# A change to a kernel

A Trainium2 kernel in raw Bass. Each change is traced through the code before it is run; then its result is given, and at the end why.

## The inputs

The reference program's inputs, by name, type and shape:

~~~text
r_dense_t: float32 [512, 256]
ids: int32 [512, 26]
tbl_0: float32 [1000, 64]
tbl_1: float32 [12500, 64]
tbl_2: float32 [1250, 64]
tbl_3: float32 [12500, 64]
tbl_4: float32 [12500, 64]
tbl_5: float32 [125000, 64]
tbl_6: float32 [1000, 64]
tbl_7: float32 [12500, 64]
tbl_8: float32 [1000, 64]
tbl_9: float32 [12500, 64]
tbl_10: float32 [125000, 64]
tbl_11: float32 [1250, 64]
tbl_12: float32 [1250, 64]
tbl_13: float32 [1250, 64]
tbl_14: float32 [1250, 64]
tbl_15: float32 [1000, 64]
tbl_16: float32 [1250, 64]
tbl_17: float32 [12500, 64]
tbl_18: float32 [1000, 64]
tbl_19: float32 [12500, 64]
tbl_20: float32 [12500, 64]
tbl_21: float32 [1000, 64]
tbl_22: float32 [1000, 64]
tbl_23: float32 [125000, 64]
tbl_24: float32 [1000, 64]
tbl_25: float32 [1250, 64]
W_top1: float32 [768, 512]
b_top1: float32 [512]
W_top2: float32 [512, 256]
b_top2: float32 [256]
W_top3: float32 [256, 1]
L0_rec_Wd: float32 [128, 256]
L0_rec_gd: float32 [128]
L0_rec_bd: float32 [128]
L0_rec_Ws: float32 [128, 64]
L0_rec_gs: float32 [128]
L0_rec_bs: float32 [128]
L0_rec_Wsi: float32 [32, 26]
L0_rec_gsi: float32 [32]
L0_rec_bsi: float32 [32]
L0_rec_Wl: float32 [512, 528]
L0_rec_gl: float32 [512]
L0_rec_bl: float32 [512]
~~~

## The kernel

This version passes the check below. Parts that the changes do not touch are left out, as marked.

~~~python
from contextlib import ExitStack
import numpy as np
import concourse.bass as bass
from concourse import mybir
ALU = mybir.AluOpType
ACT = mybir.ActivationFunctionType
AX = mybir.AxisListType
F32 = mybir.dt.float32
I32 = mybir.dt.int32
P = 128
BATCH = 512
TILES = BATCH // P
NT = 26
D = 64
E = 128
PROJ = 32
HALVES = 2
HALF = P // HALVES
GATHERS = HALF * NT // P
BLOCKS = 4
BS = HALF // BLOCKS
MB = HALVES * BS
COLS = BS * PROJ
SLOTS = PROJ + 2
ZC = PROJ + 1
DENSE = 256
DK = DENSE // P
MAXD = 512
DIMS = 384
ZK = DIMS // P
# ... lines 31 to 33 left out
PAIR_CHUNKS = 5
FEATS = PAIR_CHUNKS + 1
AUX = P - PROJ
SX, ONE = AUX - 2, AUX - 1
# ... lines 38 to 55 left out
def columns(widths):
    at, out = 0, {}
    for name, w in widths:
        out[name] = (at, at + w)
        at += w
    return out, at
VEC, VECS = columns([("gs", 1), ("gd", 1), ("bd", 1), ("gl", ZK), ("bl", ZK), ("b1", H1 // P), ("b2", H2 // P),
                     ("w3", H2 // P), ("gi", 5), ("bi", 5), ("gj", 5), ("bj", 5)])
CON, CONS = columns([("ident", P), ("centre", P), ("pick_i", 5 * PROJ), ("pick_j", 5 * PROJ), ("is_x", 5),
                     ("not_x", 5), ("spread", int(SPREAD_AT[-1]))])
def build(nc, table, ids, offsets, dense, consts, vecs, bs_row, wd_t, ws2, wsi_rep, wl_t, w1_t, w2_t, out):
    with ExitStack() as ctx:
        def sb(name, shape, dt=F32):
            return ctx.enter_context(nc.sbuf_tensor(name, shape, dt))
# ... lines 70 to 83 stand in the diff
        gram = sb("gram", [P, P])
        proj_w = sb("proj_w", [P, HALVES, E])
        wsi_raw = sb("wsi_raw", [P, GATHERS, PROJ])
        wsi_mean = sb("wsi_mean", [P, GATHERS])
# ... lines 88 to 94 stand in the diff
        wl = sb("wl", [P, FEATS, MAXD])
        w1 = sb("w1", [P, ZK + DK, H1])
        w2 = sb("w2", [P, H1 // P, H2])
        gj = sb("gj", [P, PAIR_CHUNKS])
        gj0 = sb("gj0", [P, PAIR_CHUNKS])
        bj = sb("bj", [P, PAIR_CHUNKS])
        gij = sb("gij", [P, PAIR_CHUNKS])
# ... lines 102 to 125 stand in the diff
        rstd_p = sb("rstd_p", [E, MB])
        terms = sb("terms", [E, 2, MB, SLOTS])
        pairs = sb("pairs", [P, ZC, PROJ])
        feats = sb("feats", [P, AUX + ZC * PROJ])
        packed = sb("packed", [P, 3, P])
# ... lines 131 to 137 stand in the diff
        h2_t = sb("h2_t", [P, H2 // P, P])
        y_row = sb("y_row", [1, BATCH])
        s_ids, s_con, s_vec, s_ws, s_wsi, s_bs, s_dense, s_wd, s_wl, s_w12, s_out = map(sem, (
# ... lines 141 to 146 stand in the diff
            "s_wsi_mean", "s_wsi_m", "s_wsi_c", "s_spread", "s_shift_ps", "s_shift"))
        s_pair_v, s_aux_ij, s_aux_w, s_wl_aux_ps, s_wl_aux, s_wl_g = map(sem, (
            "s_pair_v", "s_aux_ij", "s_aux_w", "s_wl_aux_ps", "s_wl_aux", "s_wl_g"))
        s_dt_ps, s_dt, s_x_ps, s_x_stats, s_x_mv, s_x_std, s_x_rstd, s_x_n, s_xt_ps, s_xt, s_xs_ps, s_xs = map(sem, (
            "s_dt_ps", "s_dt", "s_x_ps", "s_x_stats", "s_x_mv", "s_x_std", "s_x_rstd", "s_x_n", "s_xt_ps", "s_xt",
# ... lines 152 to 159 stand in the diff
            "s_feats", "s_ft_ps", "s_ft", "s_wide", "s_z_stats", "s_z_mv", "s_z_std", "s_z_rstd", "s_z_n", "s_zt_ps",
            "s_zt"))
        s_h1_ps, s_h1, s_h2_ps, s_h2, s_y_ps, s_y = map(sem, ("s_h1_ps", "s_h1", "s_h2_ps", "s_h2", "s_y_ps", "s_y"))
        def c(name):
            a, b = CON[name]
            return con[:, a:b]
        def v(name, k=0):
            a = VEC[name][0] + k
# ... lines 168 to 173 stand in the diff
            sp.dma_start(ids_raw[:], ids).then_inc(s_ids, 16)
            sp.dma_start(ids_off[:], offsets).then_inc(s_ids, 16)
            sp.dma_start(con[:], consts).then_inc(s_con, 16)
# ... lines 177 to 185 stand in the diff
            sp.wait_ge(s_y, TILES)
            sp.dma_start(out, y_row[:]).then_inc(s_out, 16)
# ... lines 188 to 195 stand in the diff
            pool.memset(feats[:, 0:SX], 0.0).then_inc(s_zeroed, 1)
            pool.memset(feats[:, ONE:ONE + 1], 1.0).then_inc(s_zeroed, 1)
            pool.memset(aux_w[:], 0.0).then_inc(s_zeroed, 1)
            pool.wait_ge(s_idx, 1)
            for t in range(TILES):
                for j in range(BLOCKS):
                    for i in new_gathers(j):
                        for h in range(HALVES):
                            at = (t * HALVES + h) * GATHERS + i
                            pool.indirect_dma_start(
                                emb[:, t, i, h * D:(h + 1) * D], None, table,
                                bass.IndirectOffsetOnAxis(ap=idx[:, at:at + 1], axis=0),
                            ).then_inc(s_rows[t * BLOCKS + j], 16)
        @block.tensor
        def _(pe):
            pe.wait_ge(s_con, 16)
            pe.wait_ge(s_ids_sum, 1)
            n = TILES * HALVES * GATHERS
            pe.transpose(turn_ps[:, 0:n], ids_sum[:], ident[0:n, 0:n]).then_inc(s_ids_t, 1)
            pe.wait_ge(s_ws, 16)
            pe.matmul(gram_ps[:, 0:P], c("centre"), ws_sb[:], start=True, stop=True).then_inc(s_ws_ps, 1)
# ... lines 217 to 262 stand in the diff
            def gram_rows(g):
                pe.wait_ge(s_emb_t, g + 1)
                if g == 0:
                    pe.wait_ge(s_gram, 2)
# ... lines 267 to 273 stand in the diff
                t, j = divmod(g, BLOCKS)
                pe.wait_ge(s_emb_n, g + 1)
# ... lines 276 to 282 stand in the diff
                    last = pe.matmul(spread_ps[:, lo * PROJ:(lo + n) * PROJ], emb_n[:, t % 2, i, :],
                                     spread[:, SPREAD_AT[k]:SPREAD_AT[k + 1], :], start=(k == mine[0]),
# ... lines 285 to 300 stand in the diff
                    q, b = divmod(m, MB // 4)
                    last = pe.matmul(pair_ps[PROJ * q:PROJ * (q + 1), b * ZC:(b + 1) * ZC],
                                     terms[:, g % 2, m, 2:SLOTS], terms[:, g % 2, m, 0:ZC], start=True, stop=True,
                                     tile_position=(0, PROJ * q))
# ... lines 305 to 312 stand in the diff
                    pe.wait_ge(s_packed, t + 1)
# ... lines 314 to 320 stand in the diff
                if t == 0:
                    pe.wait_ge(s_wl_g, PAIR_CHUNKS)
                    pe.wait_ge(s_wl_aux, 1)
                if t:
                    pe.wait_ge(s_h1, t)
                for k in range(FEATS):
                    last = pe.matmul(wide_ps[:], feats_t[:, k, :], wl[:, k, :], start=(k == 0), stop=(k == FEATS - 1))
# ... lines 328 to 335 stand in the diff
                if t == 0:
                    pe.wait_ge(s_w12, 32)
                for m in range(H1 // P):
                    for k in range(ZK + DK):
                        rhs = z_t[:, k, :] if k < ZK else dense_t[:, t, k - ZK, :]
                        last = pe.matmul(wide_ps[:, m * P:(m + 1) * P], w1[:, k, m * P:(m + 1) * P], rhs,
                                         start=(k == 0), stop=(k == ZK + DK - 1))
# ... lines 343 to 423 stand in the diff
                    act.wait_ge(s_rstd_e, g)
                n = HALVES * len(new_gathers(g % BLOCKS))
                act.activation(std_e[:, 0:n], var_c[:, 0:n], ACT.Sqrt, bias=eps[:]).then_inc(s_std_e, 1)
            def proj_std(g):
                act.wait_ge(s_var_p, g + 1)
                if g:
                    act.wait_ge(s_rstd_p, g)
# ... lines 431 to 444 stand in the diff
                if j == 0 and t:
                    act.wait_ge(s_feats, t)
                n = MB // 4
                act.copy(pairs[:, :, j * n:(j + 1) * n].rearrange("p j b -> p b j"),
                         pair_ps[:, 0:n * ZC].rearrange("p (b j) -> p b j", j=ZC)).then_inc(s_pairs, 1)
            def pack_pairs(t):
# ... lines 451 to 453 left out
                grid = feats[:, P:AUX + ZC * PROJ].rearrange("b (j i) -> b j i", i=PROJ)
                act.copy(packed[:, 0, :].rearrange("b (j i) -> b j i", i=16), grid[:, 8:16, 8:24])
                act.copy(packed[:, 1, :].rearrange("b (j i) -> b j i", i=16), grid[:, 16:24, 16:32])
                act.copy(packed[:, 2, :].rearrange("b (a j i) -> b a j i", a=2, i=8),
                         grid[:, 8:, 24:32].rearrange("b (a j) i -> b a j i", j=8)[:, 0::2]).then_inc(s_packed, 1)
            def copy_feats(t, part):
                act.wait_ge(s_ft_ps, 2 * t + part + 1)
# ... lines 461 to 474 stand in the diff
                act.wait_ge(s_h1_ps, t + 1)
                if t:
                    act.wait_ge(s_h2_ps, t)
                for m in range(H1 // P):
                    last = act.activation(h1_t[:, m, :], wide_ps[:, m * P:(m + 1) * P], ACT.Relu, bias=v("b1", m))
                last.then_inc(s_h1, 1)
            def relu2(t):
                act.wait_ge(s_h2_ps, t + 1)
# ... lines 483 to 527 stand in the diff
            dve.tensor_copy(idx[:], turn_ps[:, 0:TILES * HALVES * GATHERS]).then_inc(s_idx, 1)
            dve.wait_ge(s_vec, 16)
            dve.wait_ge(s_ws_c, 1)
            dve.tensor_scalar(ws_cg[:], ws_c[:], v("gs"), None, ALU.mult).then_inc(s_ws_cg, 1)
            dve.wait_ge(s_wsi, 16)
            dve.tensor_reduce(wsi_mean[:], wsi_raw[:], AX.X, ALU.add).then_inc(s_wsi_mean, 1)
            dve.wait_ge(s_wsi_mean, 1)
            dve.tensor_scalar(wsi_m[:], wsi_mean[:], 1.0 / PROJ, None, ALU.mult).then_inc(s_wsi_m, 1)
            dve.wait_ge(s_wsi_m, 1)
            dve.tensor_tensor(wsi_c[:], wsi_raw[:], wsi_m[:].unsqueeze(2).to_broadcast([P, GATHERS, PROJ]),
                              ALU.subtract).then_inc(s_wsi_c, 1)
            dve.wait_ge(s_con, 16)
            dve.wait_ge(s_wsi_c, 1)
            for k, (_, i, _, n) in enumerate(SPREADS):
                mask = c("spread")[:, SPREAD_AT[k]:SPREAD_AT[k + 1]]
# ... lines 543 to 587 stand in the diff
                w = len(rows)
                e = emb[:, t, rows[0]:rows[0] + w, :]
                dve.wait_ge(s_gram_rows, g + 1)
                dve.tensor_tensor(prod[:, 0:w * P].rearrange("p (i c) -> p i c", c=P),
                                  gram_ps[:, 0:w * P].rearrange("p (i c) -> p i c", c=P), e, ALU.mult)\
                   .then_inc(s_prod, 1)
                dve.wait_ge(s_prod, g + 1)
                dve.tensor_reduce(var_e[:, 0:2 * w], prod[:, 0:w * P].rearrange("p (n d) -> p n d", d=D), AX.X,
                                  ALU.add).then_inc(s_var_e, 1)
# ... lines 597 to 600 left out
            def normalise_rows(g):
                t, j = divmod(g, BLOCKS)
# ... lines 603 to 606 left out
                dve.reciprocal(rstd_e[:, 0:2 * w], std_e[:, 0:2 * w]).then_inc(s_rstd_e, 1)
                dve.wait_ge(s_rstd_e, g + 1)
                if t >= 2:
                    dve.wait_ge(s_spread_ps, (t - 1) * BLOCKS)
                dve.tensor_tensor(emb_n[:, t % 2, rows[0]:rows[0] + w, :].rearrange("p i (h d) -> p (i h) d", d=D),
# ... lines 612 to 637 stand in the diff
                    dve.wait_ge(s_ft_ps, 2 * t)
                dve.tensor_copy(feats[:, SX:SX + 1], x_sum[:, t:t + 1])
                dve.transpose(feats[:, AUX:AUX + ZC * PROJ], pairs[:].rearrange("p j b -> p (j b)")).then_inc(s_feats, 1)
            def normalise_z(t):
                dve.wait_ge(s_wide, t + 1)
                dve.bn_stats(z_stats[:], wide_ps[:]).then_inc(s_z_stats, 1)
                dve.wait_ge(s_z_stats, t + 1)
# ... lines 645 to 669 stand in the diff
    get = {k: np.asarray(a) for k, a in inputs.items() if not k.startswith("tbl_")}
    a = {"table": np.concatenate(tables, axis=0)}
    first = np.concatenate([[0], np.cumsum([x.shape[0] for x in tables])])[:NT]
    n = TILES * HALVES * GATHERS
    a["ids"] = get["ids"].reshape(n, P)
    a["offsets"] = np.tile(first, BATCH).reshape(n, P).astype(np.float32)
    a["dense"] = get["r_dense_t"].reshape(TILES, 2, BLOCKS, 2, 8, DENSE).transpose(0, 1, 3, 2, 4, 5)\
        .reshape(TILES, P, DENSE)
    a["wd_t"] = get["L0_rec_Wd"].T
    a["ws2"] = np.concatenate([get["L0_rec_Ws"]] * 2, axis=1)
    a["wsi_rep"] = np.tile(get["L0_rec_Wsi"].T, (HALF, 1)).reshape(GATHERS, P, PROJ)
    a["bs_row"] = get["L0_rec_bs"].reshape(1, E)
    chunks = pair_chunks()
    wl_t = get["L0_rec_Wl"].T
    packed = np.zeros((PAIR_CHUNKS, P, MAXD), np.float32)
    con = np.zeros((P, CONS), np.float32)
    vec = np.zeros((P, VECS), np.float32)
    def cols(name, k=0, w=1):
        return slice(CON[name][0] + k * w, CON[name][0] + (k + 1) * w)
# ... lines 689 to 698 left out
        for name, src, at in (("gi", "gsi", i), ("bi", "bsi", i), ("gj", "gsi", np.maximum(j - 1, 0)),
                              ("bj", "bsi", np.maximum(j - 1, 0))):
# ... lines 701 to 708 left out
    for name, src, w in (("gs", "L0_rec_gs", 1), ("gd", "L0_rec_gd", 1), ("bd", "L0_rec_bd", 1),
                         ("gl", "L0_rec_gl", ZK), ("bl", "L0_rec_bl", ZK), ("b1", "b_top1", H1 // P),
                         ("b2", "b_top2", H2 // P), ("w3", "W_top3", H2 // P)):
# ... lines 712 to 732 left out
~~~

## The check

Each version is built for the chip and then run in the instruction-level simulator with its race detector on. The run must end, and the outputs must be finite and agree with the reference within bounds. A version can fail by a data race, a semaphore race, a deadlock, NaN or inf, wrong values, a read of memory that it has not written, or a refusal by the build. The simulator fills memory that was never written with NaN and refuses most reads of bytes that still belong to an earlier tile.

## Change 1, to the kernel above

~~~diff
--- before.py
+++ after.py
@@ -70,14 +70,14 @@
         def sem(name):
             return ctx.enter_context(nc.semaphore(name))
         banks = [ctx.enter_context(nc.psum_tensor(f"bank{i}", [P, 512], F32)) for i in range(8)]
-        turn_ps, gram_ps, spread_ps, proj_a_ps, proj_b_ps, pair_ps, wide_ps, misc_ps = banks
+        turn_ps, gram_ps, spread_ps, wide_ps, pair_ps = banks[0:3] + banks[6:8]
+        proj_ps = banks[3:6]
         con = sb("con", [P, CONS])
         vec = sb("vec", [P, VECS])
         ids_raw = sb("ids_raw", [TILES * HALVES * GATHERS, P], I32)
         ids_off = sb("ids_off", [TILES * HALVES * GATHERS, P])
         ids_sum = sb("ids_sum", [TILES * HALVES * GATHERS, P])
         idx = sb("idx", [P, TILES * HALVES * GATHERS], I32)
-        bs_b = sb("bs_b", [NT, E])
         ws_sb = sb("ws_sb", [E, 2 * D])
         ws_c = sb("ws_c", [E, 2 * D])
         ws_cg = sb("ws_cg", [E, 2 * D])
@@ -88,7 +88,6 @@
         wsi_m = sb("wsi_m", [P, GATHERS])
         wsi_c = sb("wsi_c", [P, GATHERS, PROJ])
         spread = sb("spread", [P, int(SPREAD_AT[-1]), PROJ])
-        shift = sb("shift", [E, PROJ])
         wd = sb("wd", [P, DK, E])
         dense_sb = sb("dense_sb", [P, TILES, DENSE])
         dense_t = sb("dense_t", [P, TILES, DK, P])
@@ -102,24 +101,24 @@
         aux_w = sb("aux_w", [P, PAIR_CHUNKS, P])
         aux_i = sb("aux_i", [P, PAIR_CHUNKS, PROJ])
         aux_j = sb("aux_j", [P, PAIR_CHUNKS, PROJ])
-        ones = sb("ones", [P, 2])
+        ones = sb("ones", [P, P])
         eps = sb("eps", [P, 1])
-        x_stats = sb("x_stats", [P, 6])
-        x_mv = sb("x_mv", [P, 2])
-        x_rstd = sb("x_rstd", [P, 2])
-        x_n = sb("x_n", [P, E])
+        x_stats = sb("x_stats", [P, TILES, 6])
+        x_mv = sb("x_mv", [P, TILES, 2])
+        x_std = sb("x_std", [P, TILES])
+        x_rstd = sb("x_rstd", [P, TILES])
+        x_n = sb("x_n", [P, TILES, E])
         x_t = sb("x_t", [E, TILES, P])
         x_sum = sb("x_sum", [P, TILES])
         emb = sb("emb", [P, TILES, GATHERS, HALVES * D])
-        emb_t = sb("emb_t", [P, 4 * P])
+        emb_t = sb("emb_t", [P, 2, 4 * P])
         prod = sb("prod", [P, 4 * P])
         var_e = sb("var_e", [P, 8])
         var_c = sb("var_c", [P, 8])
         std_e = sb("std_e", [P, 8])
         rstd_e = sb("rstd_e", [P, 8])
         emb_n = sb("emb_n", [P, 2, GATHERS, HALVES * D])
-        spr = sb("spr", [P, COLS])
-        y1 = sb("y1", [E, MB, PROJ])
+        spr = sb("spr", [P, 2, HALVES, COLS])
         sq = sb("sq", [E, MB, PROJ])
         var_p = sb("var_p", [E, MB])
         std_p = sb("std_p", [E, MB])
@@ -131,7 +130,8 @@
         feats_t = sb("feats_t", [P, FEATS, P])
         z_stats = sb("z_stats", [P, 6])
         z_mv = sb("z_mv", [P, 2])
-        z_rstd = sb("z_rstd", [P, 2])
+        z_std_sb = sb("z_std_sb", [P, 1])
+        z_rstd = sb("z_rstd", [P, 1])
         z_n = sb("z_n", [P, DIMS])
         z_t = sb("z_t", [P, ZK, P])
         h1_t = sb("h1_t", [P, H1 // P, P])
@@ -141,6 +141,7 @@
             "s_ids", "s_con", "s_vec", "s_ws", "s_wsi", "s_bs", "s_dense", "s_wd", "s_wl", "s_w12", "s_out"))
         s_rows = [sem(f"s_rows{g}") for g in range(TILES * BLOCKS)]
         s_ids_sum, s_ids_t, s_idx = map(sem, ("s_ids_sum", "s_ids_t", "s_idx"))
+        s_zeroed_w = sem("s_zeroed_w")
         s_zeroed, s_ws_ps, s_ws_c, s_gram_ps, s_gram = map(sem, ("s_zeroed", "s_ws_ps", "s_ws_c", "s_gram_ps", "s_gram"))
         s_ws_cg, s_proj_ps, s_proj_w = map(sem, ("s_ws_cg", "s_proj_ps", "s_proj_w"))
         s_wsi_mean, s_wsi_m, s_wsi_c, s_spread, s_shift_ps, s_shift = map(sem, (
@@ -152,8 +153,8 @@
             "s_xs_ps", "s_xs"))
         s_turn, s_emb_t, s_gram_rows, s_prod, s_var_e, s_var_c, s_std_e, s_rstd_e, s_emb_n = map(sem, (
             "s_turn", "s_emb_t", "s_gram_rows", "s_prod", "s_var_e", "s_var_c", "s_std_e", "s_rstd_e", "s_emb_n"))
-        s_spread_ps, s_spr, s_proj, s_y1, s_sq, s_var_p, s_std_p, s_rstd_p, s_terms, s_pair_ps, s_pairs = map(sem, (
-            "s_spread_ps", "s_spr", "s_proj", "s_y1", "s_sq", "s_var_p", "s_std_p", "s_rstd_p", "s_terms",
+        s_spread_ps, s_spr, s_proj, s_sq, s_var_p, s_std_p, s_rstd_p, s_terms, s_pair_ps, s_pairs = map(sem, (
+            "s_spread_ps", "s_spr", "s_proj", "s_sq", "s_var_p", "s_std_p", "s_rstd_p", "s_terms",
             "s_pair_ps", "s_pairs"))
         s_packed = sem("s_packed")
         s_feats, s_ft_ps, s_ft, s_wide, s_z_stats, s_z_mv, s_z_std, s_z_rstd, s_z_n, s_zt_ps, s_zt = map(sem, (
@@ -168,6 +169,8 @@
             return vec[:, a:a + 1]
         ident = c("ident")
         BLOCKS_ALL = TILES * BLOCKS
+        FINISH = BLOCKS - 1 + 4
+        LAST = BLOCKS * (TILES - 1) + FINISH + 3
         block = ctx.enter_context(nc.Block())
         @block.sync
         def _(sp):
@@ -177,9 +180,11 @@
             sp.dma_start(ws_sb[:], ws2).then_inc(s_ws, 16)
             sp.dma_start(wsi_raw[:], wsi_rep.rearrange("i p c -> p i c")).then_inc(s_wsi, 16)
             sp.dma_start(vec[:], vecs).then_inc(s_vec, 16)
-            sp.dma_start(bs_b[:], bs_row.to_broadcast([NT, E])).then_inc(s_bs, 16)
             sp.dma_start(dense_sb[:], dense.rearrange("t p c -> p t c")).then_inc(s_dense, 16)
             sp.dma_start(wd[:], wd_t.rearrange("(k p) e -> p k e", p=P)).then_inc(s_wd, 16)
+            sp.wait_ge(s_zeroed_w, 4)
+            sp.dma_start(proj_w[D:D + 1, 0, :], bs_row).then_inc(s_bs, 16)
+            sp.dma_start(proj_w[0:1, 1, :], bs_row).then_inc(s_bs, 16)
             sp.dma_start(wl[:, 0:PAIR_CHUNKS, :], wl_t.rearrange("(k p) o -> p k o", p=P)).then_inc(s_wl, 16)
             sp.dma_start(w1[:], w1_t.rearrange("(k p) o -> p k o", p=P)).then_inc(s_w12, 16)
             sp.dma_start(w2[:], w2_t.rearrange("(k p) o -> p k o", p=P)).then_inc(s_w12, 16)
@@ -188,8 +193,6 @@
             sp.wait_ge(s_out, 16)
         @block.gpsimd
         def _(pool):
-            pool.memset(gram[:], 0.0).then_inc(s_zeroed, 1)
-            pool.memset(proj_w[:], 0.0).then_inc(s_zeroed, 1)
             pool.memset(ones[:], 1.0).then_inc(s_zeroed, 1)
             pool.memset(eps[:], EPS).then_inc(s_zeroed, 1)
             pool.memset(terms[:, :, :, 0:1], 1.0).then_inc(s_zeroed, 1)
@@ -217,46 +220,60 @@
             pe.wait_ge(s_ws_c, 1)
             pe.matmul(spread_ps[:, 0:P], ws_c[:], ws_c[:], start=True, stop=True).then_inc(s_gram_ps, 1)
             pe.wait_ge(s_ws_cg, 1)
-            pe.transpose(proj_a_ps[:, 0:P], ws_cg[:], ident).then_inc(s_proj_ps, 1)
-            pe.wait_ge(s_bs, 16)
+            pe.transpose(proj_ps[0][:, 0:P], ws_cg[:], ident).then_inc(s_proj_ps, 1)
+            pe.wait_ge(s_zeroed, 6)
             pe.wait_ge(s_wsi_c, 1)
-            pe.matmul(proj_b_ps[:, 0:PROJ], bs_b[:], wsi_c[0:NT, 0, :], start=True, stop=True).then_inc(s_shift_ps, 1)
+            pe.matmul(pair_ps[:, 0:PROJ], ones[0:NT, :], wsi_c[0:NT, 0, :], start=True, stop=True)\
+              .then_inc(s_shift_ps, 1)
             pe.wait_ge(s_dense, 16)
+            pe.wait_ge(s_proj_w, HALVES)
+            for t in range(TILES):
+                bank, at = proj_ps[1 + t // 2], (t % 2) * DK * P
+                for k in range(DK):
+                    last = pe.transpose(bank[:, at + k * P:at + (k + 1) * P], dense_sb[:, t, k * P:(k + 1) * P], ident)
+                if t % 2:
+                    last.then_inc(s_dt_ps, 1)
             pe.wait_ge(s_wd, 16)
             for t in range(TILES):
-                if t:
-                    pe.wait_ge(s_dt, t)
+                if t % 2 == 0:
+                    pe.wait_ge(s_dt, t // 2 + 1)
                 for k in range(DK):
-                    last = pe.transpose(misc_ps[:, k * P:(k + 1) * P], dense_sb[:, t, k * P:(k + 1) * P], ident)
-                last.then_inc(s_dt_ps, 1)
-                pe.wait_ge(s_dt, t + 1)
-                if t:
-                    pe.wait_ge(s_x_n, t)
-                for k in range(DK):
-                    last = pe.matmul(wide_ps[:, 0:E], dense_t[:, t, k, :], wd[:, k, :],
+                    last = pe.matmul(proj_ps[0][:, t * P:(t + 1) * P], dense_t[:, t, k, :], wd[:, k, :],
                                      start=(k == 0), stop=(k == DK - 1))
-                last.then_inc(s_x_ps, 1)
+            last.then_inc(s_x_ps, 1)
+            for t in range(TILES):
                 pe.wait_ge(s_x_n, t + 1)
-                if t:
-                    pe.wait_ge(s_xt, t)
-                pe.transpose(pair_ps[:, 0:P], x_n[:], ident).then_inc(s_xt_ps, 1)
-                pe.wait_ge(s_xt, t + 1)
-                if t:
-                    pe.wait_ge(s_xs, t)
-                pe.matmul(wide_ps[:, E:E + 1], x_t[:, t, :], ones[:, 0:1], start=True, stop=True).then_inc(s_xs_ps, 1)
-            pe.wait_ge(s_wl, 16)
-            pe.wait_ge(s_aux_w, 3)
-            pe.wait_ge(s_xs, TILES)
-            for k in range(PAIR_CHUNKS):
-                last = pe.matmul(wide_ps[:], aux_w[:, k, :], wl[:, k, :], start=(k == 0), stop=(k == PAIR_CHUNKS - 1))
-            last.then_inc(s_wl_aux_ps, 1)
+                last = pe.transpose(wide_ps[:, t * P:(t + 1) * P], x_n[:, t, :], ident)
+            last.then_inc(s_xt_ps, 1)
+            def sum_x():
+                pe.wait_ge(s_xt, 1)
+                pe.wait_ge(s_shift, 1)
+                for t in range(TILES):
+                    last = pe.matmul(pair_ps[:, t:t + 1], x_t[:, t, :], ones[:, 0:1], start=True, stop=True)
+                last.then_inc(s_xs_ps, 1)
+            def aux_weights():
+                pe.wait_ge(s_wl, 16)
+                pe.wait_ge(s_aux_w, 3)
+                for k in range(PAIR_CHUNKS):
+                    last = pe.matmul(wide_ps[:], aux_w[:, k, :], wl[:, k, :], start=(k == 0),
+                                     stop=(k == PAIR_CHUNKS - 1))
+                last.then_inc(s_wl_aux_ps, 1)
+            def turn_free(g):
+                pe.wait_ge(s_emb_t, g)
+                t, j = divmod(g - 2 - FINISH, BLOCKS)
+                if t >= 0 and j == 0:
+                    pe.wait_ge(s_ft, 2 * (t + 1))
+                if t >= 0 and j == 2:
+                    pe.wait_ge(s_zt, t + 1)
+                if t >= 0 and j == 3:
+                    pe.wait_ge(s_y, t + 1)
             def turn(g):
                 t, j = divmod(g, BLOCKS)
                 pe.wait_ge(s_rows[g], 16 * HALVES * len(new_gathers(j)))
                 if g == 0:
                     pe.wait_ge(s_idx, 1)
                 if g:
-                    pe.wait_ge(s_emb_t, g)
+                    turn_free(g)
                 for n, i in enumerate(new_gathers(j)):
                     last = pe.transpose(turn_ps[:, n * P:(n + 1) * P], emb[:, t, i, :], ident)
                 last.then_inc(s_turn, 1)
@@ -267,7 +284,7 @@
                 if g:
                     pe.wait_ge(s_prod, g)
                 for n, _ in enumerate(new_gathers(g % BLOCKS)):
-                    last = pe.matmul(gram_ps[:, n * P:(n + 1) * P], emb_t[:, n * P:(n + 1) * P], gram[:],
+                    last = pe.matmul(gram_ps[:, n * P:(n + 1) * P], emb_t[:, g % 2, n * P:(n + 1) * P], gram[:],
                                      start=True, stop=True)
                 last.then_inc(s_gram_rows, 1)
             def spread_rows(g):
@@ -276,7 +293,7 @@
                 if g == 0:
                     pe.wait_ge(s_spread, len(SPREADS))
                 if g:
-                    pe.wait_ge(s_spr, g)
+                    pe.wait_ge(s_spr, HALVES * g)
                 mine = [k for k, s in enumerate(SPREADS) if s[0] == j]
                 for k in mine:
                     _, i, lo, n = SPREADS[k]
@@ -285,16 +302,21 @@
                                      stop=(k == mine[-1]), skip_group_check=True)
                 last.then_inc(s_spread_ps, 1)
             def project(g):
-                pe.wait_ge(s_spr, g + 1)
                 if g == 0:
-                    pe.wait_ge(s_proj_w, HALVES)
-                    pe.wait_ge(s_shift, 1)
-                if g:
-                    pe.wait_ge(s_y1, HALVES * g)
-                for h, bank in enumerate((proj_a_ps, proj_b_ps)):
-                    pe.matmul(bank[:], proj_w[:, h, :], spr[:], start=True, stop=True).then_inc(s_proj, 1)
+                    pe.wait_ge(s_bs, 32)
+                    pe.wait_ge(s_shift, 2 * HALVES)
+                    pe.wait_ge(s_x_n, TILES)
+                for h in range(HALVES):
+                    n = HALVES * g + h
+                    pe.wait_ge(s_spr, n + 1)
+                    if n >= 3:
+                        pe.wait_ge(s_terms, n - 2)
+                    pe.matmul(proj_ps[n % 3][:], proj_w[:, h, :], spr[:, g % 2, h, :], start=True, stop=True)\
+                      .then_inc(s_proj, 1)
             def pair(g):
-                pe.wait_ge(s_terms, g + 1)
+                pe.wait_ge(s_terms, HALVES * (g + 1))
+                if g == 0:
+                    pe.wait_ge(s_xs, 1)
                 if g:
                     pe.wait_ge(s_pairs, g)
                 for m in range(MB):
@@ -305,8 +327,8 @@
                 last.then_inc(s_pair_ps, 1)
             def turn_feats(t, part):
                 pe.wait_ge(s_feats, t + 1)
-                if part == 0 and t:
-                    pe.wait_ge(s_y, t)
+                if part == 0:
+                    pe.wait_ge(s_emb_t, min(4 * t + FINISH + 2, BLOCKS_ALL))
                 if part:
                     pe.wait_ge(s_ft, 2 * t + 1)
                 if part == 0:
@@ -314,7 +336,7 @@
                 parts = [feats[:, P:2 * P], feats[:, 2 * P:3 * P], packed[:, 0, :], packed[:, 1, :], packed[:, 2, :],
                          feats[:, 0:P]]
                 for n, k in enumerate((range(0, 4), range(4, FEATS))[part]):
-                    last = pe.transpose(misc_ps[:, n * P:(n + 1) * P], parts[k], ident)
+                    last = pe.transpose(turn_ps[:, n * P:(n + 1) * P], parts[k], ident)
                 last.then_inc(s_ft_ps, 1)
             def wide(t):
                 pe.wait_ge(s_ft, 2 * (t + 1))
@@ -328,8 +350,10 @@
                 last.then_inc(s_wide, 1)
             def turn_z(t):
                 pe.wait_ge(s_z_n, t + 1)
+                pe.wait_ge(s_emb_t, min(4 * t + FINISH + 4, BLOCKS_ALL))
+                pe.wait_ge(s_ft, 2 * (t + 1))
                 for k in range(ZK):
-                    last = pe.transpose(misc_ps[:, k * P:(k + 1) * P], z_n[:, k * P:(k + 1) * P], ident)
+                    last = pe.transpose(turn_ps[:, k * P:(k + 1) * P], z_n[:, k * P:(k + 1) * P], ident)
                 last.then_inc(s_zt_ps, 1)
             def layer1(t):
                 pe.wait_ge(s_zt, t + 1)
@@ -343,81 +367,97 @@
                 last.then_inc(s_h1_ps, 1)
             def layer2(t):
                 pe.wait_ge(s_h1, t + 1)
+                pe.wait_ge(s_emb_t, min(4 * t + FINISH + 5, BLOCKS_ALL))
+                pe.wait_ge(s_zt, t + 1)
                 for m in range(H2 // P):
                     for k in range(H1 // P):
-                        last = pe.matmul(misc_ps[:, m * P:(m + 1) * P], w2[:, k, m * P:(m + 1) * P], h1_t[:, k, :],
+                        last = pe.matmul(turn_ps[:, m * P:(m + 1) * P], w2[:, k, m * P:(m + 1) * P], h1_t[:, k, :],
                                          start=(k == 0), stop=(k == H1 // P - 1))
                 last.then_inc(s_h2_ps, 1)
             def layer3(t):
                 pe.wait_ge(s_h2, t + 1)
                 for k in range(H2 // P):
-                    last = pe.matmul(misc_ps[0:1, 2 * P:3 * P], v("w3", k), h2_t[:, k, :],
+                    last = pe.matmul(turn_ps[0:1, 2 * P:3 * P], v("w3", k), h2_t[:, k, :],
                                      start=(k == 0), stop=(k == H2 // P - 1))
                 last.then_inc(s_y_ps, 1)
-            for s in range(BLOCKS_ALL + 4):
-                t, j = divmod(s - 6, BLOCKS)
+            turn(0)
+            sum_x()
+            for s in range(LAST + 1):
+                t, j = divmod(s - FINISH, BLOCKS)
                 if s < BLOCKS_ALL:
-                    turn(s)
+                    gram_rows(s)
+                if s + 1 < BLOCKS_ALL:
+                    turn(s + 1)
+                if 0 <= s - 1 < BLOCKS_ALL:
+                    spread_rows(s - 1)
                 if t >= 0 and j == 0:
                     turn_feats(t, 0)
-                if t >= 0 and j == 1:
+                if t >= 0 and j == 2:
                     turn_z(t)
-                if 1 <= s <= BLOCKS_ALL:
-                    spread_rows(s - 1)
+                if t >= 0 and j == 3:
+                    layer2(t)
+                if 0 <= s - 2 < BLOCKS_ALL:
+                    project(s - 2)
+                if s == 3:
+                    aux_weights()
                 if t >= 0 and j == 0:
                     turn_feats(t, 1)
                 if t >= 0 and j == 1:
+                    wide(t)
+                if t >= 0 and j == 2:
                     layer1(t)
-                if s < BLOCKS_ALL:
-                    gram_rows(s)
-                if t >= 0 and j == 1:
-                    layer2(t)
-                if 1 <= s <= BLOCKS_ALL:
-                    project(s - 1)
-                if t >= 0 and j == 0:
-                    wide(t)
-                if t >= 0 and j == 1:
+                if t >= 0 and j == 3:
                     layer3(t)
-                if 2 <= s <= BLOCKS_ALL + 1:
-                    pair(s - 2)
+                if 0 <= s - 3 < BLOCKS_ALL:
+                    pair(s - 3)
         @block.scalar
         def _(act):
             act.wait_ge(s_ws_ps, 1)
             act.copy(ws_c[:], gram_ps[:, 0:P]).then_inc(s_ws_c, 1)
             act.wait_ge(s_gram_ps, 1)
-            act.wait_ge(s_zeroed, 8)
+            act.wait_ge(s_zeroed_w, 4)
             for h in range(HALVES):
                 a = slice(h * D, (h + 1) * D)
                 act.mul(gram[a, a], spread_ps[a, a], 1.0 / E).then_inc(s_gram, 1)
             act.wait_ge(s_proj_ps, 1)
             for h in range(HALVES):
                 a = slice(h * D, (h + 1) * D)
-                act.copy(proj_w[a, h, :], proj_a_ps[a, 0:E]).then_inc(s_proj_w, 1)
+                act.copy(proj_w[a, h, :], proj_ps[0][a, 0:E]).then_inc(s_proj_w, 1)
+            act.wait_ge(s_vec, 16)
+            for n in range(TILES // 2):
+                act.wait_ge(s_dt_ps, n + 1)
+                act.copy(dense_t[:, 2 * n:2 * n + 2, :, :],
+                         proj_ps[1 + n][:].rearrange("p (t k b) -> p t k b", t=2, k=DK)).then_inc(s_dt, 1)
             act.wait_ge(s_shift_ps, 1)
-            act.copy(shift[:], proj_b_ps[:, 0:PROJ]).then_inc(s_shift, 1)
-            act.wait_ge(s_vec, 16)
-            for t in range(TILES):
-                act.wait_ge(s_dt_ps, t + 1)
-                act.copy(dense_t[:, t, :, :], misc_ps[:, 0:DK * P].rearrange("p (k b) -> p k b", b=P)).then_inc(s_dt, 1)
-                act.wait_ge(s_x_mv, t + 1)
-                act.activation(x_rstd[:, 0:1], x_mv[:, 1:2], ACT.Sqrt, bias=eps[:]).then_inc(s_x_std, 1)
-                act.wait_ge(s_xt_ps, t + 1)
-                act.activation(x_t[:, t, :], pair_ps[:, 0:P], ACT.Identity, bias=v("bd"), scale=v("gd")).then_inc(s_xt, 1)
-                act.wait_ge(s_xs_ps, t + 1)
-                act.copy(x_sum[:, t:t + 1], wide_ps[:, E:E + 1]).then_inc(s_xs, 1)
-            act.wait_ge(s_wl_aux_ps, 1)
-            act.copy(wl[:, PAIR_CHUNKS, :], wide_ps[:]).then_inc(s_wl_aux, 1)
+            for h, row in enumerate((D, 0)):
+                for parity in range(2):
+                    act.copy(spr[row:row + 1, parity, h, :].rearrange("o (b p) -> o b p", p=PROJ),
+                             pair_ps[row:row + 1, 0:PROJ].unsqueeze(1).to_broadcast([1, BS, PROJ])).then_inc(s_shift, 1)
+            act.wait_ge(s_zeroed, 6)
+            act.wait_ge(s_x_mv, TILES)
+            act.activation(x_std[:], x_mv[:, :, 1], ACT.Sqrt, bias=eps[:]).then_inc(s_x_std, 1)
+            act.wait_ge(s_xt_ps, 1)
+            act.activation(x_t[:], wide_ps[:].rearrange("e (t b) -> e t b", b=P), ACT.Identity, bias=v("bd"),
+                           scale=v("gd")).then_inc(s_xt, 1)
+            def copy_sums():
+                act.wait_ge(s_xs_ps, 1)
+                act.copy(x_sum[:], pair_ps[:, 0:TILES]).then_inc(s_xs, 1)
+            def copy_aux():
+                act.wait_ge(s_wl_aux_ps, 1)
+                act.copy(wl[:, PAIR_CHUNKS, :], wide_ps[:]).then_inc(s_wl_aux, 1)
             def copy_turned(g):
                 act.wait_ge(s_turn, g + 1)
-                if g:
-                    act.wait_ge(s_gram_rows, g)
+                if g >= 2:
+                    act.wait_ge(s_gram_rows, g - 1)
                 n = len(new_gathers(g % BLOCKS)) * P
-                act.copy(emb_t[:, 0:n], turn_ps[:, 0:n]).then_inc(s_emb_t, 1)
+                act.copy(emb_t[:, g % 2, 0:n], turn_ps[:, 0:n]).then_inc(s_emb_t, 1)
             def copy_spread(g):
                 act.wait_ge(s_spread_ps, g + 1)
-                if g:
-                    act.wait_ge(s_proj, HALVES * g)
-                act.copy(spr[:], spread_ps[:]).then_inc(s_spr, 1)
+                if g >= 2:
+                    act.wait_ge(s_proj, HALVES * (g - 1))
+                for h in range(HALVES):
+                    a = slice(h * D, (h + 1) * D)
+                    act.copy(spr[a, g % 2, h, :], spread_ps[a, :]).then_inc(s_spr, 1)
             def row_std(g):
                 act.wait_ge(s_var_c, g + 1)
                 if g:
@@ -431,14 +471,16 @@
                 act.activation(std_p[:], var_p[:], ACT.Sqrt, bias=eps[:], scale=1.0 / PROJ).then_inc(s_std_p, 1)
             def z_std(t):
                 act.wait_ge(s_z_mv, t + 1)
-                act.activation(z_rstd[:, 0:1], z_mv[:, 1:2], ACT.Sqrt, bias=eps[:]).then_inc(s_z_std, 1)
+                act.activation(z_std_sb[:], z_mv[:, 1:2], ACT.Sqrt, bias=eps[:]).then_inc(s_z_std, 1)
             def squares(g):
                 if g:
                     act.wait_ge(s_var_p, g)
                 for h in range(HALVES):
-                    a = slice(h * BS, (h + 1) * BS)
-                    act.wait_ge(s_y1, HALVES * g + h + 1)
-                    act.activation(sq[:, a, :], y1[:, a, :], ACT.Square).then_inc(s_sq, 1)
+                    n = HALVES * g + h
+                    act.wait_ge(s_proj, n + 1)
+                    act.activation(sq[:, h * BS:(h + 1) * BS, :],
+                                   proj_ps[n % 3][:].rearrange("e (b p) -> e b p", p=PROJ), ACT.Square)\
+                       .then_inc(s_sq, 1)
             def copy_pairs(g):
                 t, j = divmod(g, BLOCKS)
                 act.wait_ge(s_pair_ps, g + 1)
@@ -461,14 +503,14 @@
                 if part == 0 and t:
                     act.wait_ge(s_wide, t)
                 a, b = ((0, 4), (4, FEATS))[part]
-                act.copy(feats_t[:, a:b, :], misc_ps[:, 0:(b - a) * P].rearrange("p (k b) -> p k b", b=P))\
+                act.copy(feats_t[:, a:b, :], turn_ps[:, 0:(b - a) * P].rearrange("p (k b) -> p k b", b=P))\
                    .then_inc(s_ft, 1)
             def scale_z(t):
                 act.wait_ge(s_zt_ps, t + 1)
                 if t:
                     act.wait_ge(s_h1_ps, t)
                 for k in range(ZK):
-                    last = act.activation(z_t[:, k, :], misc_ps[:, k * P:(k + 1) * P], ACT.Identity,
+                    last = act.activation(z_t[:, k, :], turn_ps[:, k * P:(k + 1) * P], ACT.Identity,
                                           bias=v("bl", k), scale=v("gl", k))
                 last.then_inc(s_zt, 1)
             def relu1(t):
@@ -483,45 +525,55 @@
                 if t:
                     act.wait_ge(s_y_ps, t)
                 for m in range(H2 // P):
-                    last = act.activation(h2_t[:, m, :], misc_ps[:, m * P:(m + 1) * P], ACT.Relu, bias=v("b2", m))
+                    last = act.activation(h2_t[:, m, :], turn_ps[:, m * P:(m + 1) * P], ACT.Relu, bias=v("b2", m))
                 last.then_inc(s_h2, 1)
             def copy_y(t):
                 act.wait_ge(s_y_ps, t + 1)
-                src = misc_ps[0:1, 2 * P:3 * P].rearrange("o (h q j b) -> o h j q b", h=2, q=2, j=BLOCKS)
+                src = turn_ps[0:1, 2 * P:3 * P].rearrange("o (h q j b) -> o h j q b", h=2, q=2, j=BLOCKS)
                 dst = y_row[0:1, t * P:(t + 1) * P].rearrange("o (h j q b) -> o h j q b", h=2, q=2, j=BLOCKS)
                 for h in range(2):
                     last = act.copy(dst[:, h], src[:, h])
                 last.then_inc(s_y, 1)
-            for s in range(BLOCKS_ALL + 4):
-                t, j = divmod(s - 6, BLOCKS)
+            copy_turned(0)
+            copy_sums()
+            for s in range(LAST + 1):
+                t, j = divmod(s - FINISH, BLOCKS)
                 if t >= 0 and j == 0:
                     pack_pairs(t)
+                if s + 1 < BLOCKS_ALL:
+                    copy_turned(s + 1)
                 if s < BLOCKS_ALL:
-                    copy_turned(s)
+                    row_std(s)
+                if 0 <= s - 1 < BLOCKS_ALL:
+                    copy_spread(s - 1)
                 if t >= 0 and j == 0:
                     copy_feats(t, 0)
-                if t >= 0 and j == 1:
+                if t >= 0 and j == 2:
                     scale_z(t)
-                if 1 <= s <= BLOCKS_ALL:
-                    copy_spread(s - 1)
+                if t >= 0 and j == 3:
+                    relu2(t)
+                if 0 <= s - 2 < BLOCKS_ALL:
+                    squares(s - 2)
+                if s == 3:
+                    copy_aux()
                 if t >= 0 and j == 0:
                     copy_feats(t, 1)
+                if 0 <= s - 2 < BLOCKS_ALL:
+                    proj_std(s - 2)
                 if t >= 0 and j == 1:
+                    z_std(t)
+                if t >= 0 and j == 2:
                     relu1(t)
-                    relu2(t)
-                if s < BLOCKS_ALL:
-                    row_std(s)
-                if 1 <= s <= BLOCKS_ALL:
-                    squares(s - 1)
-                    proj_std(s - 1)
-                if t >= 0 and j == 1:
+                if t >= 0 and j == 3:
                     copy_y(t)
-                if t >= 0 and j == 0:
-                    z_std(t)
-                if 2 <= s <= BLOCKS_ALL + 1:
-                    copy_pairs(s - 2)
+                if 0 <= s - 3 < BLOCKS_ALL:
+                    copy_pairs(s - 3)
         @block.vector
         def _(dve):
+            dve.memset(gram[:], 0.0).then_inc(s_zeroed_w, 1)
+            dve.memset(proj_w[:], 0.0).then_inc(s_zeroed_w, 1)
+            dve.memset(spr[D:P, :, 0, :], 0.0).then_inc(s_zeroed_w, 1)
+            dve.memset(spr[0:D, :, 1, :], 0.0).then_inc(s_zeroed_w, 1)
             dve.wait_ge(s_ids, 32)
             dve.tensor_tensor(ids_sum[:], ids_raw[:], ids_off[:], ALU.add).then_inc(s_ids_sum, 1)
             dve.wait_ge(s_ids_t, 1)
@@ -543,45 +595,46 @@
                 dve.tensor_tensor(spread[:, SPREAD_AT[k]:SPREAD_AT[k + 1], :],
                                   mask.unsqueeze(2).to_broadcast([P, n, PROJ]),
                                   wsi_c[:, i:i + 1, :].to_broadcast([P, n, PROJ]), ALU.mult).then_inc(s_spread, 1)
+            dve.wait_ge(s_x_ps, 1)
             for t in range(TILES):
-                dve.wait_ge(s_x_ps, t + 1)
-                dve.bn_stats(x_stats[:], wide_ps[:, 0:E]).then_inc(s_x_stats, 1)
+                dve.bn_stats(x_stats[:, t, :], proj_ps[0][:, t * P:(t + 1) * P]).then_inc(s_x_stats, 1)
+            for t in range(TILES):
                 dve.wait_ge(s_x_stats, t + 1)
-                dve.bn_aggr(x_mv[:], x_stats[:]).then_inc(s_x_mv, 1)
-                dve.wait_ge(s_x_mv, t + 1)
-                dve.wait_ge(s_x_std, t + 1)
-                dve.reciprocal(x_rstd[:, 1:2], x_rstd[:, 0:1]).then_inc(s_x_rstd, 1)
-                dve.wait_ge(s_x_rstd, t + 1)
-                if t:
-                    dve.wait_ge(s_xt_ps, t)
-                dve.tensor_scalar(x_n[:], wide_ps[:, 0:E], x_mv[:, 0:1], x_rstd[:, 1:2], ALU.subtract, ALU.mult)\
-                   .then_inc(s_x_n, 1)
-            a, b = VEC["gj"]
-            dve.tensor_tensor(gj0[:], vec[:, a:b], c("not_x"), ALU.mult).then_inc(s_pair_v, 1)
-            a, b = VEC["bj"]
-            dve.tensor_tensor(bj[:], vec[:, a:b], c("not_x"), ALU.mult).then_inc(s_pair_v, 1)
-            dve.wait_ge(s_pair_v, 2)
-            dve.tensor_tensor(gj[:], gj0[:], c("is_x"), ALU.add).then_inc(s_pair_v, 1)
-            dve.wait_ge(s_pair_v, 3)
-            a, b = VEC["gi"]
-            dve.tensor_tensor(gij[:], vec[:, a:b], gj[:], ALU.mult).then_inc(s_pair_v, 1)
-            dve.wait_ge(s_zeroed, 8)
-            for k in range(PAIR_CHUNKS):
-                pick_i = c("pick_i")[:, k * PROJ:(k + 1) * PROJ]
-                pick_j = c("pick_j")[:, k * PROJ:(k + 1) * PROJ]
-                dve.tensor_scalar(aux_i[:, k, :], pick_i, v("gi", k), bj[:, k:k + 1], ALU.mult, ALU.mult)
-                dve.tensor_scalar(aux_j[:, k, :], pick_j, v("bi", k), gj[:, k:k + 1], ALU.mult, ALU.mult)\
-                   .then_inc(s_aux_ij, 1)
-            dve.wait_ge(s_aux_ij, PAIR_CHUNKS)
-            a, b = VEC["bi"]
-            dve.tensor_tensor(aux_w[:, :, AUX:P], aux_i[:], aux_j[:], ALU.add).then_inc(s_aux_w, 1)
-            dve.tensor_tensor(aux_w[:, :, SX], vec[:, a:b], c("is_x"), ALU.mult).then_inc(s_aux_w, 1)
-            dve.scalar_tensor_tensor(aux_w[:, :, ONE], vec[:, a:b], float(E), bj[:], ALU.mult, ALU.mult)\
-               .then_inc(s_aux_w, 1)
-            dve.wait_ge(s_pair_v, 4)
-            dve.wait_ge(s_wl_aux_ps, 1)
-            for k in range(PAIR_CHUNKS):
-                dve.tensor_scalar(wl[:, k, :], wl[:, k, :], gij[:, k:k + 1], None, ALU.mult).then_inc(s_wl_g, 1)
+                dve.bn_aggr(x_mv[:, t, :], x_stats[:, t, :]).then_inc(s_x_mv, 1)
+            dve.wait_ge(s_x_std, 1)
+            dve.reciprocal(x_rstd[:], x_std[:]).then_inc(s_x_rstd, 1)
+            dve.wait_ge(s_x_rstd, 1)
+            for t in range(TILES):
+                dve.tensor_scalar(x_n[:, t, :], proj_ps[0][:, t * P:(t + 1) * P], x_mv[:, t, 0:1], x_rstd[:, t:t + 1],
+                                  ALU.subtract, ALU.mult).then_inc(s_x_n, 1)
+            def pair_weights():
+                a, b = VEC["gj"]
+                dve.tensor_tensor(gj0[:], vec[:, a:b], c("not_x"), ALU.mult).then_inc(s_pair_v, 1)
+                a, b = VEC["bj"]
+                dve.tensor_tensor(bj[:], vec[:, a:b], c("not_x"), ALU.mult).then_inc(s_pair_v, 1)
+                dve.wait_ge(s_pair_v, 2)
+                dve.tensor_tensor(gj[:], gj0[:], c("is_x"), ALU.add).then_inc(s_pair_v, 1)
+                dve.wait_ge(s_pair_v, 3)
+                a, b = VEC["gi"]
+                dve.tensor_tensor(gij[:], vec[:, a:b], gj[:], ALU.mult).then_inc(s_pair_v, 1)
+                dve.wait_ge(s_zeroed, 6)
+                for k in range(PAIR_CHUNKS):
+                    pick_i = c("pick_i")[:, k * PROJ:(k + 1) * PROJ]
+                    pick_j = c("pick_j")[:, k * PROJ:(k + 1) * PROJ]
+                    dve.tensor_scalar(aux_i[:, k, :], pick_i, v("gi", k), bj[:, k:k + 1], ALU.mult, ALU.mult)
+                    dve.tensor_scalar(aux_j[:, k, :], pick_j, v("bi", k), gj[:, k:k + 1], ALU.mult, ALU.mult)\
+                       .then_inc(s_aux_ij, 1)
+                dve.wait_ge(s_aux_ij, PAIR_CHUNKS)
+                a, b = VEC["bi"]
+                dve.tensor_tensor(aux_w[:, :, AUX:P], aux_i[:], aux_j[:], ALU.add).then_inc(s_aux_w, 1)
+                dve.tensor_tensor(aux_w[:, :, SX], vec[:, a:b], c("is_x"), ALU.mult).then_inc(s_aux_w, 1)
+                dve.scalar_tensor_tensor(aux_w[:, :, ONE], vec[:, a:b], float(E), bj[:], ALU.mult, ALU.mult)\
+                   .then_inc(s_aux_w, 1)
+            def scale_wl():
+                dve.wait_ge(s_pair_v, 4)
+                dve.wait_ge(s_wl_aux_ps, 1)
+                for k in range(PAIR_CHUNKS):
+                    dve.tensor_scalar(wl[:, k, :], wl[:, k, :], gij[:, k:k + 1], None, ALU.mult).then_inc(s_wl_g, 1)
             def row_variances(g):
                 t, j = divmod(g, BLOCKS)
                 rows = new_gathers(j)
@@ -612,26 +665,25 @@
                                   e.rearrange("p i (h d) -> p (i h) d", d=D),
                                   rstd_e[:, 0:2 * w].unsqueeze(2).to_broadcast([P, 2 * w, D]), ALU.mult)\
                    .then_inc(s_emb_n, 1)
-            def shift_rows(g):
-                if g:
-                    dve.wait_ge(s_terms, g)
-                for h, bank in enumerate((proj_a_ps, proj_b_ps)):
-                    dve.wait_ge(s_proj, HALVES * g + h + 1)
-                    dve.tensor_tensor(y1[:, h * BS:(h + 1) * BS, :], bank[:].rearrange("e (b p) -> e b p", p=PROJ),
-                                      shift[:].unsqueeze(1).to_broadcast([E, BS, PROJ]), ALU.add).then_inc(s_y1, 1)
             def normalise_proj(g):
                 t, j = divmod(g, BLOCKS)
                 dve.wait_ge(s_sq, HALVES * (g + 1))
                 dve.tensor_reduce(var_p[:], sq[:], AX.X, ALU.add).then_inc(s_var_p, 1)
                 if g >= 2:
                     dve.wait_ge(s_pair_ps, g - 1)
+                if g == 0:
+                    dve.wait_ge(s_xt, 1)
                 x = x_t[:, t, :].rearrange("e (q j b) -> e q j b", q=4, j=BLOCKS)[:, :, j, :]
                 dve.tensor_copy(terms[:, g % 2, :, 1].rearrange("e (q b) -> e q b", q=4), x)
                 dve.wait_ge(s_std_p, g + 1)
                 dve.reciprocal(rstd_p[:], std_p[:]).then_inc(s_rstd_p, 1)
                 dve.wait_ge(s_rstd_p, g + 1)
-                dve.tensor_tensor(terms[:, g % 2, :, 2:SLOTS], y1[:],
-                                  rstd_p[:].unsqueeze(2).to_broadcast([E, MB, PROJ]), ALU.mult).then_inc(s_terms, 1)
+                for h in range(HALVES):
+                    a = slice(h * BS, (h + 1) * BS)
+                    dve.tensor_tensor(terms[:, g % 2, a, 2:SLOTS],
+                                      proj_ps[(HALVES * g + h) % 3][:].rearrange("e (b p) -> e b p", p=PROJ),
+                                      rstd_p[:, a].unsqueeze(2).to_broadcast([E, BS, PROJ]), ALU.mult)\
+                       .then_inc(s_terms, 1)
             def turn_pairs(t):
                 dve.wait_ge(s_pairs, BLOCKS * (t + 1))
                 if t:
@@ -645,25 +697,26 @@
                 dve.bn_aggr(z_mv[:], z_stats[:]).then_inc(s_z_mv, 1)
                 dve.wait_ge(s_z_mv, t + 1)
                 dve.wait_ge(s_z_std, t + 1)
-                dve.reciprocal(z_rstd[:, 1:2], z_rstd[:, 0:1]).then_inc(s_z_rstd, 1)
+                dve.reciprocal(z_rstd[:], z_std_sb[:]).then_inc(s_z_rstd, 1)
                 dve.wait_ge(s_z_rstd, t + 1)
                 if t:
                     dve.wait_ge(s_zt_ps, t)
-                dve.tensor_scalar(z_n[:], wide_ps[:, 0:DIMS], z_mv[:, 0:1], z_rstd[:, 1:2], ALU.subtract, ALU.mult)\
+                dve.tensor_scalar(z_n[:], wide_ps[:, 0:DIMS], z_mv[:, 0:1], z_rstd[:], ALU.subtract, ALU.mult)\
                    .then_inc(s_z_n, 1)
-            for s in range(BLOCKS_ALL + 4):
-                t, j = divmod(s - 6, BLOCKS)
+            for s in range(LAST + 1):
+                t, j = divmod(s - FINISH, BLOCKS)
                 if t >= 0 and j == 0:
                     turn_pairs(t)
                 if s < BLOCKS_ALL:
                     row_variances(s)
-                if 1 <= s <= BLOCKS_ALL:
-                    shift_rows(s - 1)
-                if s < BLOCKS_ALL:
                     normalise_rows(s)
-                if 1 <= s <= BLOCKS_ALL:
-                    normalise_proj(s - 1)
-                if t >= 0 and j == 0:
+                if s == 1:
+                    pair_weights()
+                if 0 <= s - 2 < BLOCKS_ALL:
+                    normalise_proj(s - 2)
+                if s == 4:
+                    scale_wl()
+                if t >= 0 and j == 1:
                     normalise_z(t)
 def layout(inputs):
     tables = [np.asarray(inputs[f"tbl_{k}"]) for k in range(NT)]
~~~

### Trace

1. The hunks in order.
 - Banks: turn 0, gram 1, spread 2, `proj_ps` 3 to 5, wide 6, pair 7. `misc_ps` goes and its users in the loop move to `turn_ps`. `bs_b`, `shift` and `y1` go.
 - Buffers: `ones` becomes [P,P]; `x_*` hold all tiles; `emb_t` gets 2 slots; `spr` becomes [P,2,HALVES,512]; `x_std` and `z_std_sb` are new.
 - Semaphores: `s_zeroed_w` is new, `s_y1` goes, and `s_spr` and `s_terms` count halves.
 - SP: two DMAs put `bs_row` into `proj_w`. Pool loses two memsets; DVE gains four.
 - PE, ACT and DVE: batched dense preamble, then a loop of 23 trips (FINISH = 7, LAST = 12+7+3 = 22).

2. Zeroing counts. Pool increments `s_zeroed` for `ones`, `eps`, `terms`, two `feats` pieces and `aux_w`: 6, and the waits say 6. DVE increments `s_zeroed_w` for `gram`, `proj_w` and two `spr` regions: 4. These memsets come before any DVE wait, so SP and ACT cannot stall on them for ever.

3. Bias rows. `proj_w[D:D+1, 0, :]` and `proj_w[0:1, 1, :]` are DMA targets after `s_zeroed_w` 4. Does ACT write the same bytes? It writes rows 0–63 of h=0 and 64–127 of h=1, so no. Both DMAs share `s_bs`, and the only wait is 32, the full sum, which the Trainium skill's DMA page requires. `project(0)` has it.

4. Algebra of the bias. Formerly shift[e,p] = Σn bs[e]·wsi_c[n,p]. Now `ones[0:NT,:]` against `wsi_c[0:NT,0,:]` puts Σn wsi_c[n,p] in every row of `pair_ps`. ACT copies row 64 into `spr[64, parity, 0]` and row 0 into `spr[0, parity, 1]`, repeated 16 times over 512 columns. Multiplied by bs in `proj_w` row 64 or row 0, the same value results. `copy_spread` writes `spr[a, g%2, h]` only on its own half, so bias rows and zeros survive. All of `spr` is written before `project(0)`: zeros by DVE, ordered through ACT's wait and `s_shift` 4; data by `s_spr` n+1.

5. Dense preamble. Tiles 0,1 fill bank 4 and tiles 2,3 bank 5; `s_dt_ps` reaches 2. ACT copies each bank whole, `s_dt` 2. The matmuls overwrite `proj_ps[0]`, last read by ACT for `proj_w`; PE waited for `s_proj_w` 2. The four groups there run one after another, so a later start clears bits but not finished data. DVE reads after `s_x_ps` 1. `x_mv` is written by four `bn_aggr`; ACT waits 4, then increments `s_x_std`, which DVE awaits, so the dropped DVE wait on `s_x_mv` is covered. `reciprocal` is followed by its own wait of 1. `project(0)` waits `s_x_n` 4 before reusing bank 3.

6. `sum_x` waits only `s_shift` 1 although four copies read `pair_ps`. Can PE overwrite while copies 2 to 4 read? It also waits `s_xt` 1, raised by an ACT instruction after all four; the skill's PSUM page calls ScalarE's queue strict FIFO with updates firing on completion. Closed. `pair(0)` waits `s_xs` 1 before overwriting the sums. `aux_weights` overwrites `wide_ps` after the same `s_xt`.

7. `emb_t` ring: `copy_turned(g)` waits `s_gram_rows` g−1, so group g−2 has been consumed. `spr` ring: `copy_spread(g)` waits `s_proj` 2(g−1), both halves of g−2. `spread_rows(g)` waits `s_spr` 2g, both halves copied. All match.

8. Three-bank projection ring. For n=3 (g=1, h=1) PE waits `s_terms` 1: the terms of n=0, bank 3, are finished. For n=4 it waits 2, n=1 finished; for n=31 it waits 29, n=28 finished. ACT's squares of that old bank precede its terms, because DVE waits `s_sq` 2(g+1). Can DVE and ACT meet in one bank? While DVE reads n=0 and 1, n=2 is in the third bank; n=3 needs `s_proj` 4, raised only after terms of n=0. No conflict.

9. `turn_ps` sharing, with turns left. `turn(g)` runs in trip g−1. `turn_feats(0)` is in trip 7 after turn(8), and waits `s_emb_t` 9. turn(9) has divmod(0,4)=(0,0) and waits `s_ft` 2. `turn_z(0)` in trip 9 waits `s_emb_t` 11; turn(11), j=2, waits `s_zt` 1. `layer2(0)` in trip 10 waits 12; turn(12), j=3, waits `s_y` 1. Every handover is held.

10. The tail. Old `turn_feats` waited `s_y` t; that wait is gone. For t=1 turn(12) supplies it. For t=2, trip 15 would need turn(16), which does not exist, and `min(17, 16)` says nothing of `copy_y(1)`. What holds it? Part 0 still has `pe.wait_ge(s_packed, t + 1)`. ACT raises `s_packed` 3 in `pack_pairs(2)`, at the head of trip 15, behind `copy_y(1)` of trip 14 in the same FIFO. For t=3 it is trip 19 behind trip 18. Closed. In the tail `turn_z` waits `s_ft` 2(t+1), `layer2` waits `s_zt`, and `layer3` waits `s_h2`.

11. Deadlock in a steady trip, s=9: PE runs gram_rows(9), turn(10), spread_rows(8), turn_z(0), project(7), layer1(0), pair(6). ACT runs copy_turned(10), row_std(9), copy_spread(8), scale_z(0), squares(7), proj_std(7), relu1(0), copy_pairs(6): the same order. turn_z needs DVE's normalise_z of trip 8, whose wide(0) is in PE trip 8 and z_std in ACT trip 8. project(7) needs `s_terms` 13, DVE trip 8. pair(6) needs terms 14, also DVE trip 8. In trip 7, `turn_feats` needs `pack_pairs` and `turn_pairs`, both at the head and fed by copy_pairs(3) of trip 6. copy_pairs(4), at the end of trip 7, needs `s_feats` 1 from that head. No cycle.

12. First trips: `aux_weights` in trip 3 needs `s_aux_w` 3 from DVE trip 1; `scale_wl` in DVE trip 4 needs PE trip 3; `copy_aux` sits in ACT trip 3. Last trips: pair(15) in 18, turn_pairs(3) in 19, normalise_z(3) in 20, layer3(3) in 22, giving SP's `s_y` 4.

13. Other buffers. `terms` parity is held by `s_pair_ps` g−1; `x_t` by `s_xt` for g=0; `z_std_sb` is rewritten only after a later `s_z_mv`, behind DVE's reciprocal. `ones` is read after `s_zeroed` 6. The engine operands fit: 512 fp32 columns per matmul, one PSUM input per DVE instruction, and one-partition copies at partitions 0 and 64. SBUF growth is about 6 KiB net; the exact total cannot be formed with `SPREAD_AT` left out, but the printed buffers look to be well under 208 KiB.

14. Weighing. No fault was found. The riskiest access is `turn_feats(2, 0)` writing `turn_ps` after `copy_y(1)` with the `s_y` wait removed; `pe.wait_ge(s_packed, t + 1)` closes it through ACT's order. The forecast is that the version passes.

Verdict before the run: it passes the check (chance of passing: 86 in 100).

### Result

The version passed the check.

## Why change 1 passed

A near version failed with a data race:

~~~text
PsumBankConflict: PSUM bank conflict (core 0): DVE READ(bank3) and the earlier PE WRITE(bank3) both use PSUM bank 3, partitions 0-31, and nothing orders them: the earlier instruction is PE instruction #21 and engine DVE is only synchronized with PE instructions through #15.
Prior Instruction I-424 :  PE Matmult out=[dt.float32@bank3_set+384:[[512, 128], [1, 128]]] in=[dt.float32@wd_set+128:[[256, 128], [1, 128]], dt.float32@dense_t_set+896:[[1024, 128], [1, 128]]] start_tensor_calc=False stop_tensor_calc=True tile_size=(128, 128) tile_position=(0, 0)  update:S[s_x_ps]++1
[cut]
~~~

From that version to this one:

~~~diff
--- before.py
+++ after.py
@@ -241,5 +241,5 @@
                     last = pe.matmul(proj_ps[0][:, t * P:(t + 1) * P], dense_t[:, t, k, :], wd[:, k, :],
                                      start=(k == 0), stop=(k == DK - 1))
-                last.then_inc(s_x_ps, 1)
+            last.then_inc(s_x_ps, 1)
             for t in range(TILES):
                 pe.wait_ge(s_x_n, t + 1)
@@ -294,5 +294,5 @@
                     pe.wait_ge(s_spread, len(SPREADS))
                 if g:
-                    pe.wait_ge(s_spr, g)
+                    pe.wait_ge(s_spr, HALVES * g)
                 mine = [k for k, s in enumerate(SPREADS) if s[0] == j]
                 for k in mine:
@@ -596,6 +596,6 @@
                                   mask.unsqueeze(2).to_broadcast([P, n, PROJ]),
                                   wsi_c[:, i:i + 1, :].to_broadcast([P, n, PROJ]), ALU.mult).then_inc(s_spread, 1)
+            dve.wait_ge(s_x_ps, 1)
             for t in range(TILES):
-                dve.wait_ge(s_x_ps, t + 1)
                 dve.bn_stats(x_stats[:, t, :], proj_ps[0][:, t * P:(t + 1) * P]).then_inc(s_x_stats, 1)
             for t in range(TILES):
~~~

The place that broke in the near version is the shared bank for the dense projection. All four tiles go to `proj_ps[0][:, t * P:(t + 1) * P]`: disjoint columns of one 512-column bank, bank 3. DVE then reads it with `bn_stats`.

In the passing version `last.then_inc(s_x_ps, 1)` stands after the tile loop, and `dve.wait_ge(s_x_ps, 1)` precedes every read. One increment, on the last tile's second matmul, therefore covers all eight matmuls.

The near version incremented per tile and waited `t + 1`. The writer in its message is PE #21, at `bank3_set+384` with stop set: tile 3, second matmul. DVE was synchronized through #15, six matmuls earlier, which is tile 0's second. The reader's own line is cut; it is likely tile 0's `bn_stats`, released by the first increment, which does not cover the matmuls into the other tiles' columns. The diff's remaining line, `HALVES * g` on `s_spr`, repairs a separate wait that guards `spread_ps` in bank 2, and has no part in this message.

The deciding rule is in the Trainium skill's PSUM page and in the message: two engines must be kept apart by bank and 32-partition quadrant, not by address, so disjoint columns do not help. Before the change, the one x region in `wide_ps` was handed back and forth through `s_x_ps` and `s_x_n`, tile by tile.

On a chip. No chip run of this version is shown, and a pass in the simulator leaves that open.

The trace in hindsight. The forecast was right. Step 5 decided it with "DVE reads after `s_x_ps` 1", but it argued only that later groups leave finished data alone; it did not say that the whole bank is off limits, or that the single increment sits on the last matmul.

No step misleads the verdict, but step 4's "All of `spr` is written before `project(0)`" is too wide: the data halves of parity 1 come from `copy_spread(1)`, for which `project(0)` does not wait. `project(0)` reads parity 0 only, and `s_spr` 1 and 2 cover its data, so the conclusion stands. Step 14 ranked `turn_feats(2, 0)` as riskiest; its closing through `s_packed` 3, raised in ACT trip 15 behind `copy_y(1)` of trip 14, recounts correctly.

Step 13 rested on left-out sizes for the SBUF total, `SPREAD_AT` and `H1` among them; the pass shows that the build had room. Printed growth is 5,616 bytes. The pass also settles steps 11 and 12: the loop of 23 trips ended.

To carry over. When a batched preamble puts several tiles' matmuls in one PSUM bank, check that the reading engine waits for the last matmul into that bank, not just for its own tile's columns.
